# A change to a kernel

A Trainium2 kernel in raw Bass. Each change is traced through the code before it is run; then its result is given, and at the end why.

## The inputs

From the reference program:

~~~python
kernel_name = 'mk_adj_preln_d4_adj_r2_1d2a18'
~~~

The reference program's inputs, by name, type and shape:

~~~text
x: float32 [16, 512, 128]
adj: float32 [512, 512]
L0_gnn_alpha_train: float32 [512]
L0_gnn_w: float32 [128, 128]
L0_gnn_d: float32 [128]
L0_gnn_fc_in_w: float32 [128, 128]
L0_gnn_fc_in_b: float32 [128]
L1_gnn_W: float32 [128, 128]
L1_gnn_a: float32 [256, 1]
L2_gnn_W_lin: float32 [128, 128]
L2_gnn_W_val: float32 [128, 128]
L2_gnn_a: float32 [4, 32]
L2_gnn_W_out: float32 [128, 128]
L2_gnn_src: int32 [256]
L2_gnn_dst: int32 [256]
L3_gnn_Wc: float32 [128, 128]
L3_gnn_bc: float32 [128]
L3_gnn_g1: float32 [128]
L3_gnn_be1: float32 [128]
L3_gnn_Wq: float32 [128, 128]
L3_gnn_Wk: float32 [128, 128]
L3_gnn_Wv: float32 [128, 128]
L3_gnn_Wo: float32 [128, 128]
L3_gnn_bo: float32 [128]
L3_gnn_g2: float32 [128]
L3_gnn_be2: float32 [128]
L3_gnn_W1: float32 [128, 256]
L3_gnn_b1: float32 [256]
L3_gnn_W2: float32 [256, 128]
L3_gnn_b2: float32 [128]
L3_gnn_g3: float32 [128]
L3_gnn_be3: float32 [128]
~~~

## The kernel

This version passes the check below. Parts that the changes do not touch are left out, as marked.

~~~python
from contextlib import ExitStack
from functools import partial
from math import comb
import concourse.bass as bass
from concourse import mybir
F32 = mybir.dt.float32
R32 = mybir.dt.float32r
I32 = mybir.dt.int32
BF16 = mybir.dt.bfloat16
ALU = mybir.AluOpType
ACT = mybir.ActivationFunctionType
AX = mybir.AxisListType.X
B, N, D = 16, 512, 128
P = 128
NT = N // P
H = 4
HD = D // H
E = 256
ET = E // P
HID = 2 * D
EPS = 1e-5
STEPS = 8
DT = 1.0 / STEPS
CB = 4
NCH = B // CB
BLOCKS = 3
# ... lines 27 to 31 left out
NAMES = ["x", "adj", "alpha", "w", "d", "fcw", "fcb", "W1g", "ag", "Wlin", "Wval", "aL2", "Wout", "src", "dst",
         "Wc", "bc", "g1", "be1", "Wq", "Wk", "Wv", "Wo", "bo", "g2", "be2", "W1", "b1", "W2", "b2", "g3", "be3"]
ROWS = ["fcb", "bc", "g1", "be1", "bo", "g2", "be2", "b2", "g3", "be3"]
# ... lines 35 to 40 left out
def build(nc, t_in, out):
    ctx = ExitStack()
    with ctx:
# ... lines 44 to 46 left out
        def sem(name):
            if name not in sems:
                sems[name] = nc.alloc_semaphore(f"{name}_{part[0]}")
            return sems[name]
        bank = [ctx.enter_context(nc.psum_tensor(f"bank{i}", [P, 512], F32)) for i in range(8)]
        x1_dram = nc.dram_tensor("x_after_l0", (B, N, D), F32, kind="Internal").ap()
        x3_dram = nc.dram_tensor("x_after_l2", (B, N, D), F32, kind="Internal").ap()
        res_dram = nc.dram_tensor("attn_residual", (B, N, D), F32, kind="Internal").ap()
        v_dram = nc.dram_tensor("values", (B, N, D), F32, kind="Internal").ap()
# ... lines 56 to 66 left out
        src_rows = sb("src_rows", [P, ET, N])
        seg_bias = sb("seg_bias", [P, ET, E])
        same_src = sb("same_src", [P, ET, E])
        logA = sb("logA", [P, ET])
        W = {n: sb("w_" + n, [P, D]) for n in ["W1g", "Wc", "Wq", "Wk", "Wv", "Wo", "WlinT", "WvalT", "WoutT"]}
        W1 = sb("w_W1", [P, HID])
        W2 = sb("w_W2", [P, 2, D])
        rowv = sb("rowv", [P, len(ROWS), D])
        row = {n: rowv[:, i, :] for i, n in enumerate(ROWS)}
# ... lines 76 to 81 left out
        def row4(name, c=NT):
            return row[name].unsqueeze(1).broadcast_to([P, c, D])
        k = Shared(t_in=t_in, out=out, bank=bank, sem=sem, nodes1=nodes1, row=row, row4=row4, W=W, W1=W1, W2=W2,
                   x1_dram=x1_dram, x3_dram=x3_dram, res_dram=res_dram, v_dram=v_dram, rowv=rowv, b1c=b1c,
                   ident=ident, ones=ones, neg_half=neg_half, lap_hi=lap_hi, lap_lo=lap_lo, mask_gat=mask_gat,
                   mask_att=mask_att, zsplit=zsplit, edge_pick=edge_pick, src_rows=src_rows, seg_bias=seg_bias,
# ... lines 88 to 99 left out
def build_front(nc, k):
    t_in, bank, sem, W, row = k.t_in, k.bank, k.sem, k.W, k.row
    SLOTS = 5
    with ExitStack() as c:
# ... lines 104 to 113 left out
        PT_hi, PT_lo, P2T_hi, P2T_lo = (sb(n, [P, NT, N], R32) for n in ["PT_hi", "PT_lo", "P2T_hi", "P2T_lo"])
        P_row, P2T = (sb(n, [P, NT, N]) for n in ["P_row", "P2T"])
        zs, xres = P_row, P2T
        PT, = early([("PT", [P, NT, N])])
        P3T_hi, P3T_lo = (sb(n, [P, NT, N], R32) for n in ["P3T_hi", "P3T_lo"])
        w_raw, fcw_raw, Wlin_raw, Wval_raw, Wout_raw, wT, wTd, fcb_b, a_rows, junk2, Rp, FR = early(
            [(n, [P, D]) for n in ["raw_w", "raw_fcw", "raw_Wlin", "raw_Wval", "raw_Wout", "wT", "wTd", "fcb_b"]]
            + [(n, [P, 2, D]) for n in ["a_rows", "junk2"]] + [(n, [P, STEPS + 1, D]) for n in ["Rp", "FR"]])
        raw = {"w": w_raw, "fcw": fcw_raw, "Wlin": Wlin_raw, "Wval": Wval_raw, "Wout": Wout_raw}
        Z_hi, Z_lo = (sb(n, [P, NT, CB * D], R32) for n in ["Z_hi", "Z_lo"])
        x0T, U1T, U2T = (sb(n, [P, CB, N]) for n in ["x0T", "U1T", "U2T"])
        UT = [x0T, U1T, U2T]
        xin = [sb(f"l0_x{u}", [P, NT, D]) for u in range(CB)]
        zsplit = k.zsplit
        G = sb("G", [P, STEPS + 1, D])
        bias = sb("l0_bias", [P, BLOCKS, NT, D])
        stats = sb("l0_stats", [P, CB, NT, 6])
        mv = sb("l0_mv", [P, CB, NT, 2])
# ... lines 132 to 138 stand in the diff
        edge_c = sb("edge_c", [P, 2, ET])
        a0e = sb("a0e", [P, ET])
        alpha = sb("alpha_c", [P, NT])
        sg = sb("sg", [P, 5, NT])
        dcol = sb("dcol", [P, 1])
        dclip = sb("dclip", [P, 1])
        fcb_col = sb("fcb_col", [P, 1])
        acol = sb("acol", [P, 1])
        pone = sb("pone", [P, 2, NT])
        ssq = sb("ssq", [P, SQUARINGS])
        nrm = sb("nrm", [P, SQUARINGS])
        vec = sb("vec", [P, 2, NT])
        dots = sb("dots", [P, 2])
        small = sb("small", [P, 2, NT])
        lam = sb("lam", [P, 4])
# ... lines 154 to 156 left out
        step_loads = [
            (raw["w"][:], t_in["w"]), (raw["fcw"][:], t_in["fcw"]),
            (dcol[:], t_in["d"].rearrange("(p o) -> p o", o=1)),
            (fcb_col[:], t_in["fcb"].rearrange("(p o) -> p o", o=1)),
            (raw["Wlin"][:], t_in["Wlin"]), (raw["Wval"][:], t_in["Wval"]), (raw["Wout"][:], t_in["Wout"]),
        ]
        late_loads = [
# ... lines 164 to 180 left out
        def by_batch(ap):
            return ap.rearrange("p (b d) -> p b d", d=D)
# ... lines 183 to 189 left out
        def _(sp):
# ... lines 191 to 203 left out
            for dst, src in late_loads:
                load(dst, src, "late_loaded")
# ... lines 206 to 223 left out
            sp.wait_ge(sem("late_loaded"), 16 * len(late_loads))
        @block.gpsimd
        def _(pool):
            def scale_bias(b):
# ... lines 228 to 230 left out
                nc.gpsimd.tensor_scalar(rs[:, u, 0, :], mv[:, u, :, 1], EPS, None, ALU.add
                                        ).then_inc(sem("x0_vareps"), 1)
                nc.gpsimd.tensor_scalar(rs[:, u, 2, :], mv[:, u, :, 0], -1.0, None, ALU.mult
# ... lines 234 to 238 left out
                nc.gpsimd.tensor_tensor(rs[:, u, 3, :], rs[:, u, 2, :], rs[:, u, 1, :], ALU.mult
# ... lines 240 to 254 left out
            for s in range(NT):
                pool.wait_ge(sem("adjT"), s + 1)
                nc.gpsimd.tensor_tensor(asym[:, s, :], adj[:, s, :], asym[:, s, :], ALU.add).then_inc(sem("asym"), 1)
            for b in range(2, CB):
                scale_bias(b)
            for ch in range(NCH):
                if ch == 0:
                    nc.gpsimd.tensor_scalar(k.mask_gat[:], adj[:], 0.0, -BIG, ALU.is_equal, ALU.mult
                                            ).then_inc(sem("masks"), 1)
                for b in range((ch + 1) * CB, min((ch + 2) * CB, B)):
                    scale_bias(b)
                    pool.wait_ge(sem("bias"), 2 * BLOCKS * NT)
                for t in range(NT):
                    pool.wait_ge(sem(f"l0_res{t}"), 16 * (ch + 1))
                    nc.gpsimd.tensor_tensor(by_batch(xres[:, t, :]), by_batch(xres[:, t, :]),
                                            bias[:, 0, t:t + 1, :].broadcast_to([P, CB, D]), ALU.add
                                            ).then_inc(sem("l0_resb"), 1)
            pool.wait_ge(sem("norm_part"), SQUARINGS)
            nc.gpsimd.tensor_scalar(k.mask_att[:], adj[:], 0.0, MASKED / QK_SCALE, ALU.is_le, ALU.mult
# ... lines 274 to 285 left out
            for e in range(ET):
# ... lines 287 to 290 left out
                nc.gpsimd.tensor_scalar(k.src_rows[:, e, :], node_row[:], edge_c[:, 0, e:e + 1], None,
                                        ALU.is_equal).then_inc(sem("rows"), 1)
            pool.wait_ge(sem("pick"), 2 * NT)
            nc.gpsimd.tensor_tensor(k.edge_pick[:, :, 0:E], pick_s[:], k.edge_pick[:, :, E:].bitcast(F32), ALU.add
                                    ).then_inc(sem("pick"), 1)
        @block.scalar
        def _(act):
            def relu(b):
                u = b % CB
                act.wait_ge(sem("x0_bias"), b + 1)
                for t in range(NT):
                    nc.scalar.activation(xin[u][:, t, :], xin[u][:, t, :], ACT.Relu, scale=rs[:, u, 1, t:t + 1],
                                         bias=rs[:, u, 3, t:t + 1]).then_inc(sem("x0_relu"), 1)
            def split_z(b):
                act.wait_ge(sem("x0_relu"), (b + 1) * NT)
                need(act, sem("u_ready"), 2 * (b - 1))
                nc.scalar.copy(zsplit[:, b % 2, 0, :], xin[b % CB][:].rearrange("p t d -> p (t d)")
                               ).then_inc(sem("z_hi"), 1)
            def keep_x0T(b):
                act.wait_ge(sem("x0_turned"), b + 1)
                nc.scalar.copy(x0T[:, b % CB, :], bank[6][:]).then_inc(sem("x0T"), 1)
            def keep_u1(b):
                act.wait_ge(sem("u_ready"), 2 * b + 1)
                nc.scalar.copy(U1T[:, b % CB, :], bank[4][:]).then_inc(sem("u1T"), 1)
            def z_hi(ch, lev, t):
                act.wait_ge(sem("l0_sum"), (2 * ch + lev) * NT + t + 1)
                if lev == 1:
                    act.wait_ge(sem("l0_level"), (BLOCKS * ch + 2) * NT)
                elif ch:
                    act.wait_ge(sem("l0_level"), BLOCKS * ch * NT)
                nc.scalar.copy(Z_hi[:, t, :], zs[:, t, :]).then_inc(sem("l0_Zhi"), 1)
# ... lines 322 to 324 left out
                                     accum_out=ssq[:, q:q + 1]).then_inc(sem("norm_part"), 1)
            def scale(q, t):
                act.wait_ge(sem("nrm"), q + 1)
                act.wait_ge(sem("square"), NT * q + t + 1)
                nc.scalar.activation(S[(q + 1) % 2][:, t, :], bank[7][:], ACT.Copy, scale=nrm[:, q:q + 1]
                                     ).then_inc(sem("scaled"), 1)
            def aside(slot):
                q, r = squaring(slot)
                if q is None:
                    return
                if r == 0:
                    square_sum(q)
                else:
                    scale(q, r - 1)
            act.wait_ge(sem("alpha_loaded"), 16)
            nc.scalar.activation(sg[:, 0, :], alpha[:], ACT.Exp, scale=-1.0).then_inc(sem("exp_alpha"), 1)
# ... lines 341 to 352 stand in the diff
                relu(b)
            for s in range(NT):
                act.wait_ge(sem("p_square"), s + 1)
                nc.scalar.copy(P2T_hi[:, s, :], bank[4 + s][:]).then_inc(sem("P2T_hi"), 1)
            slot = 0
            for ch in range(NCH):
                for j in range(CB):
                    b = ch * CB + j
                    keep_x0T(b)
                    keep_u1(b)
                    if j < CB - 2:
                        split_z(b + 2)
                    if ch == 0:
                        act.wait_ge(sem("p_cube"), j + 1)
                        nc.scalar.copy(P3T_hi[:, j, :], bank[j][:]).then_inc(sem("P3T_hi"), 1)
                    aside(slot)
                    slot += 1
                for lev in range(BLOCKS):
                    for t in range(NT):
# ... lines 372 to 375 left out
                        if lev == 2 and t < 2 and ch < NCH - 1:
                            split_z((ch + 1) * CB + t)
# ... lines 378 to 383 left out
            nc.scalar.copy(k.lap_hi[:], lap[:]).then_inc(sem("lap_hi"), 1)
            act.wait_ge(sem("edge_weight"), ET)
            act.wait_ge(sem("zeroed"), 5)
            nc.scalar.activation(k.logA[:], a0e[:], ACT.Ln, bias=tiny[:]).then_inc(sem("log_edge"), 1)
        @block.vector
        def _(dve):
# ... lines 390 to 398 left out
            def split_z(b):
                dve.wait_ge(sem("z_hi"), b + 1)
                nc.vector.tensor_tensor(zsplit[:, b % 2, 1, :], xin[b % CB][:].rearrange("p t d -> p (t d)"),
                                        zsplit[:, b % 2, 0, :].bitcast(F32), ALU.subtract).then_inc(sem("z_lo"), 1)
            def keep_u2(b):
                dve.wait_ge(sem("u_ready"), 2 * b + 2)
                nc.vector.tensor_copy(U2T[:, b % CB, :], bank[5][:]).then_inc(sem("u2T"), 1)
            def z_sum(ch, lev, t):
                dve.wait_ge(sem("l0_level"), (BLOCKS * ch + lev) * NT + t + 1)
                nc.vector.tensor_tensor(by_batch(zs[:, t, :]), by_batch(bank[t][:]),
                                        bias[:, BLOCKS - 1 - lev, t:t + 1, :].broadcast_to([P, CB, D]), ALU.add
                                        ).then_inc(sem("l0_sum"), 1)
            def z_low(ch, lev, t):
                dve.wait_ge(sem("l0_Zhi"), (2 * ch + lev) * NT + t + 1)
                nc.vector.tensor_tensor(Z_lo[:, t, :], zs[:, t, :], Z_hi[:, t, :].bitcast(F32), ALU.subtract
                                        ).then_inc(sem("l0_Zlo"), 1)
            def final(ch, t):
                dve.wait_ge(sem("l0_level"), (BLOCKS * (ch + 1) - 1) * NT + t + 1)
                dve.wait_ge(sem("l0_resb"), ch * NT + t + 1)
                nc.vector.tensor_tensor(xres[:, t, :], bank[t][:], xres[:, t, :], ALU.add
                                        ).then_inc(sem(f"l0_final{t}"), 1)
            def aside(slot):
# ... lines 421 to 424 left out
                elif q is None and r == 0:
                    dve.wait_ge(sem("scaled"), SQUARINGS * NT + 1)
                    nc.vector.tensor_reduce(vec[:, 0, :], S[SQUARINGS % 2][:].bitcast(F32), AX, ALU.add
                                            ).then_inc(sem("vec"), 1)
            def step_weights():
                dve.wait_ge(sem("exp_alpha"), 1)
                nc.vector.tensor_scalar(sg[:, 1, :], sg[:, 0, :], 1.0, None, ALU.add).then_inc(sem("sig"), 1)
                dve.wait_ge(sem("sig"), 1)
                nc.vector.reciprocal(sg[:, 2, :], sg[:, 1, :]).then_inc(sem("sig"), 1)
                dve.wait_ge(sem("sig"), 2)
                nc.vector.tensor_scalar(sg[:, 3, :], sg[:, 2, :], DT / 2, None, ALU.mult).then_inc(sem("sig"), 1)
                nc.vector.tensor_scalar(sg[:, 4, :], sg[:, 2, :], -DT / 2, None, ALU.mult).then_inc(sem("sig"), 1)
                dve.wait_ge(sem("sig"), 4)
                dve.wait_ge(sem("adj_loaded"), 16)
                dve.wait_ge(sem("ident_ready"), 1)
                for t in range(NT):
                    nc.vector.tensor_scalar(P_row[:, t, :], adj[:, t, :], sg[:, 3, t:t + 1], None, ALU.mult
                                            ).then_inc(sem("p_row"), 1)
                dve.wait_ge(sem("p_row"), NT)
                for t in range(NT):
                    sl = P_row[:, t, cols(t)]
                    nc.vector.scalar_tensor_tensor(sl, k.ident[:], sg[:, 4, t:t + 1], sl, ALU.mult, ALU.add
                                                   ).then_inc(sem("p_row"), 1)
            def weights():
                dve.wait_ge(sem("step_loaded"), 16 * len(step_loads))
                dve.wait_ge(sem("zeroed"), 5)
                nc.vector.tensor_scalar(dclip[:], dcol[:], 0.0, 1.0, ALU.max, ALU.min).then_inc(sem("dclip"), 1)
                nc.vector.tensor_scalar(fcb_b[:], k.ones[:], fcb_col[:], None, ALU.mult).then_inc(sem("fcb_wide"), 1)
                dve.wait_ge(sem("dclip"), 1)
                dve.wait_ge(sem("weights_turned"), 5)
                nc.vector.tensor_copy(wT[:], bank[0][:, 0:P]).then_inc(sem("wT"), 1)
                nc.vector.tensor_scalar(wTd[:], bank[0][:, 0:P], dclip[:], None, ALU.mult).then_inc(sem("wT"), 1)
# ... lines 457 to 467 stand in the diff
                nc.vector.tensor_copy(P2T[:, s, :], bank[4 + s][:]).then_inc(sem("P2T"), 1)
                nc.vector.tensor_tensor(P2T_lo[:, s, :], bank[4 + s][:], P2T_hi[:, s, :].bitcast(F32), ALU.subtract
                                        ).then_inc(sem("P2T_lo"), 1)
            def p_cubed(s):
                dve.wait_ge(sem("P3T_hi"), s + 1)
                nc.vector.tensor_tensor(P3T_lo[:, s, :], bank[s][:], P3T_hi[:, s, :].bitcast(F32), ALU.subtract
                                        ).then_inc(sem("P3T_lo"), 1)
            def r_first():
                dve.wait_ge(sem("w_eff"), 1)
                nc.vector.tensor_scalar(Rp[:, 1, :], bank[0][:, 0:P], DT, None, ALU.mult
                                        ).then_inc(sem("R_half"), 1)
                nc.vector.tensor_copy(Rp[:, 0, :], k.ident[:]).then_inc(sem("R_half"), 1)
                dve.wait_ge(sem("R_half"), 2)
                nc.vector.scalar_tensor_tensor(Rp[:, 1, :], k.ident[:], 1.0 - DT, Rp[:, 1, :], ALU.mult,
                                               ALU.add).then_inc(sem("R_power"), 1)
            def r_powers(q):
                lo, hi = [(2, 2), (3, 4), (5, 8)][q]
                dve.wait_ge(sem("R_product"), q + 1)
                nc.vector.tensor_copy(Rp[:, lo:hi + 1, :],
                                      bank[2][:, 0:(hi - lo + 1) * D].rearrange("p (k d) -> p k d", d=D)
                                      ).then_inc(sem("R_power"), 1)
            def products_with_r():
                for q in range(2):
                    dve.wait_ge(sem("FR_product"), q + 1)
                    nc.vector.tensor_copy(FR[:, 1 + 4 * q:5 + 4 * q, :],
# ... lines 493 to 523 stand in the diff
                                                       G[:, i, :], ALU.mult, ALU.add).then_inc(sem("G_sum"), 1)
            def attention_vectors():
                dve.wait_ge(sem("late_loaded"), 16 * len(late_loads))
                for q in range(2):
                    nc.vector.tensor_tensor_reduce(junk2[:, q, :], W["W1g"][:], a_rows[:, q, :], 1.0, 0.0, ALU.mult,
                                                   ALU.add, k.gat_a[:, q:q + 1]).then_inc(sem("gat_a"), 1)
                dve.wait_ge(sem("gat_a"), 2)
                nc.vector.tensor_scalar(k.gat_a2b[:], k.ones[:], k.gat_a[:, 1:2], None, ALU.mult
                                        ).then_inc(sem("gat_a"), 1)
                for h in range(H):
                    r = slice(HD * h, HD * h + HD)
                    nc.vector.tensor_copy(k.head_a4[r, h:h + 1], acol[r, :]).then_inc(sem("head_a"), 1)
                    nc.vector.tensor_scalar(k.head_a[r, h, :], k.ones[r, :], acol[r, :], None, ALU.mult
                                            ).then_inc(sem("head_a"), 1)
            def top_eigenvalue():
                dve.wait_ge(sem("A_vec"), 1)
                nc.vector.tensor_copy(vec[:, 1, :], bank[7][:, 0:NT]).then_inc(sem("vec"), 1)
                dve.wait_ge(sem("vec"), 2)
                for q in range(2):
                    nc.vector.tensor_tensor_reduce(small[:, q, :], vec[:, 1, :], vec[:, 1 - q, :], 1.0, 0.0,
                                                   ALU.mult, ALU.add, dots[:, q:q + 1]).then_inc(sem("dots"), 1)
# ... lines 545 to 547 left out
                nc.vector.tensor_tensor(lam[:, 1:2], lam[:, 0:1], bank[7][:, 8:9], ALU.mult).then_inc(sem("lam"), 1)
                dve.wait_ge(sem("lam"), 2)
                nc.vector.tensor_scalar(lam[:, 2:3], lam[:, 1:2], 0.5, 1e-8, ALU.mult, ALU.add).then_inc(sem("lam"), 1)
# ... lines 551 to 553 left out
                nc.vector.tensor_scalar(two_lam[:], lam[:, 3:4], 2.0, None, ALU.mult).then_inc(sem("lam"), 1)
                dve.wait_ge(sem("lam"), 5)
            def laplacian(s):
                dve.wait_ge(sem("adj_returned"), s + 1)
                nc.vector.tensor_scalar(lap[:, s, :], bank[4 + s][:], two_lam[:], None, ALU.mult
                                        ).then_inc(sem("lap"), 1)
            def edge_numbers():
                dve.wait_ge(sem("edge_loaded"), 16 * len(edge_loads))
                nc.vector.tensor_copy(edge_f[:], edge_i[:]).then_inc(sem("edge_f"), 1)
                nc.vector.tensor_copy(edge_c[:], edge_ci[:]).then_inc(sem("edge_f"), 1)
            def edge_weights():
                dve.wait_ge(sem("rows"), 3 * ET)
                for e in range(ET):
                    dve.wait_ge(sem("adj_picked"), e + 1)
                    nc.vector.tensor_tensor_reduce(junk[:, e, :], bank[4 + e][:], dst_rows[:, e, :], 1.0, 0.0,
                                                   ALU.mult, ALU.add, a0e[:, e:e + 1]
# ... lines 570 to 600 stand in the diff
                    b = ch * CB + j
                    if j < CB - 2:
                        split_z(b + 2)
# ... lines 604 to 609 stand in the diff
                    for t in range(NT):
                        if lev < BLOCKS - 1:
                            z_sum(ch, lev, t)
                            if lev == 0 and ch < NCH - 1:
                                statistics((ch + 1) * CB + t)
                            if lev == 0:
                                z_low(ch, lev, t)
                        else:
                            final(ch, t)
                            if t < 2 and ch < NCH - 1:
                                split_z((ch + 1) * CB + t)
                        aside(slot)
                        slot += 1
                        if ch == NCH - 1 and lev == 0 and t == 0:
                            top_eigenvalue()
                        elif ch == NCH - 1 and lev == 0 and t == 1:
                            for s in range(NT):
                                laplacian(s)
                            dve.wait_ge(sem("lap"), NT)
                            for s in range(NT):
                                diagonal = lap[:, s, cols(s)]
                                nc.vector.tensor_tensor(diagonal, diagonal, k.ident[:], ALU.subtract
                                                        ).then_inc(sem("lap"), 1)
                        elif ch == NCH - 1 and lev == 0 and t == 2:
# ... lines 634 to 639 left out
            for e in range(ET):
                nc.vector.tensor_scalar(logAb[:, e, :], k.ones[:], k.logA[:, e:e + 1], None, ALU.mult
                                        ).then_inc(sem("logAb"), 1)
            dve.wait_ge(sem("lap_hi"), 1)
            nc.vector.tensor_tensor(k.lap_lo[:], lap[:], k.lap_hi[:].bitcast(F32), ALU.subtract
# ... lines 645 to 647 left out
            for e in range(ET):
                nc.vector.tensor_tensor(k.seg_bias[:, e, :], k.seg_bias[:, e, :], bank[7][:, 0:E], ALU.add
                                        ).then_inc(sem("seg"), 1)
        @block.tensor
        def _(pe):
# ... lines 653 to 664 left out
            def turn_p():
                pe.wait_ge(sem("p_row"), 2 * NT)
                for s in range(NT):
# ... lines 668 to 670 left out
                    mm.then_inc(sem("p_turned"), 1)
            def p_product(right, s, to, done):
                for t in range(NT):
                    mm = nc.tensor.matmul(bank[to][:], P_row[:, t, cols(s)], right[:, t, :], start=(t == 0),
                                          stop=(t == NT - 1))
                mm.then_inc(sem(done), 1)
# ... lines 677 to 680 left out
            def r_product(q):
                left, lo, hi = [(1, 1, 1), (2, 1, 2), (4, 1, 4)][q]
                pe.wait_ge(sem("R_power"), q + 1)
                nc.tensor.matmul(bank[2][:, 0:(hi - lo + 1) * D], Rp[:, left, :],
# ... lines 685 to 696 left out
            def p_ones():
                pe.wait_ge(sem("p_one"), 1)
                for t in range(NT):
                    for s in range(NT):
                        mm = nc.tensor.matmul(bank[3][:, t:t + 1], PT[:, s, cols(t)], pone[:, 0, s:s + 1],
# ... lines 702 to 709 left out
            def apply_p(b, which):
                hi, lo = [(PT_hi, PT_lo), (P2T_hi, P2T_lo)][which]
# ... lines 712 to 720 left out
            def right_products(ch, lev, t):
                k0 = BLOCKS * (BLOCKS - 1 - lev)
                for b in range(CB):
                    for i in range(BLOCKS):
                        mm = nc.tensor.matmul(bank[t][:, b * D:(b + 1) * D], UT[i][:, b, cols(t)], G[:, STEPS - k0 - i, :],
                                              start=(b == 0 and i == 0),
                                              stop=(lev == 0 and b == CB - 1 and i == BLOCKS - 1))
# ... lines 728 to 742 left out
            def aside(slot):
# ... lines 744 to 750 left out
                elif q is not None:
# ... lines 752 to 764 left out
            def return_adj():
                def free(s):
                    if s == 0:
                        pe.wait_ge(sem("u1T"), B)
                    elif s == 1:
                        pe.wait_ge(sem("u2T"), B)
                    elif s == 2:
                        pe.wait_ge(sem("nrm"), SQUARINGS)
                    else:
                        pe.wait_ge(sem("lam"), 2)
                turn_adj("adj_returned", free)
            def pick_adj():
                pe.wait_ge(sem("pick"), NT)
                pe.wait_ge(sem("lap"), NT)
                for e in range(ET):
                    for t in range(NT):
                        mm = nc.tensor.matmul(bank[4 + e][:], pick_s[:, t, cols(e)], adj[:, t, :],
                                              start=(t == 0), stop=(t == NT - 1))
                    mm.then_inc(sem("adj_picked"), 1)
            pe.wait_ge(sem("adj_loaded"), 16)
            pe.wait_ge(sem("ident_ready"), 1)
# ... lines 786 to 805 stand in the diff
                    b = ch * CB + j
                    need(pe, sem("nrm"), normed[0])
                    turned[0] = b + 1
                    turn_x0(b)
                    for which in range(2):
                        apply_p(b, which)
                    if ch == 0:
                        if j == 0:
                            pe.wait_ge(sem("FR"), 3)
                            pe.wait_ge(sem("gb"), STEPS + 1)
                        p_product(P2T, j, j, "p_cube")
                    aside(slot)
                    slot += 1
                for lev in range(BLOCKS):
                    for t in range(NT):
                        if lev == 0 and t == 0:
# ... lines 822 to 824 left out
                            if ch == 0:
                                pe.wait_ge(sem("G_sum"), STEPS + 1 + sum(STEPS - i for i in range(STEPS)))
# ... lines 827 to 839 left out
                        elif ch == NCH - 1 and lev == 0 and t == 1:
# ... lines 841 to 1101 left out
def build_layers(nc, k):
    bank, sem, W, row4 = k.bank, k.sem, k.W, k.row4
    with ExitStack() as c:
        def sb(name, shape, dt=F32):
            return c.enter_context(nc.sbuf_tensor(name, shape, dt))
        def tile(name):
            return sb(name, [P, NT, D])
# ... lines 1109 to 1117 left out
        h2_hi, h2_lo = sb("h2_hi", [P, NT, D], R32), sb("h2_lo", [P, NT, D], R32)
# ... lines 1119 to 1123 left out
        U = sb("edge_us", [P, ET * D])
# ... lines 1125 to 1127 left out
        h_hi, h_lo = sb("h_hi", [P, NT, D], R32), sb("h_lo", [P, NT, D], R32)
# ... lines 1129 to 1164 left out
        def ln_rstd(pool, tag, n):
            _, mv, rs = ln_mem[tag]
            ready_alone(pool, tag + "_aggr", n, NT, NT)
            nc.gpsimd.tensor_scalar(rs[:, 0, :], mv[:, :, 1], EPS, None, ALU.add).then_inc(sem(tag + "_vareps"), 1)
            ready(pool, tag + "_vareps", n)
            nc.gpsimd.tensor_tensor(rs[:, 1, :], rs[:, 0, :], k.neg_half[:], ALU.pow).then_inc(sem(tag + "_rs"), 1)
        def ln_scale_bias(pool, tag, n):
# ... lines 1172 to 1174 left out
            nc.gpsimd.tensor_scalar(rs[:, 0, :], mv[:, :, 1], EPS, None, ALU.add).then_inc(sem(tag + "_vareps"), 1)
            nc.gpsimd.tensor_scalar(rs[:, 2, :], mv[:, :, 0], -1.0, None, ALU.mult).then_inc(sem(tag + "_vareps"), 1)
# ... lines 1177 to 1179 left out
            nc.gpsimd.tensor_tensor(rs[:, 3, :], rs[:, 2, :], rs[:, 1, :], ALU.mult).then_inc(sem(tag + "_bias"), 1)
        def ln_relu(act, tag, n, src, dst):
            rs = ln_mem[tag][2]
            ready(act, tag + "_bias", n)
            for t in range(NT):
                nc.scalar.activation(dst[:, t, :], src[:, t, :], ACT.Relu, scale=rs[:, 1, t:t + 1],
                                     bias=rs[:, 3, t:t + 1]).then_inc(sem(tag + "_h"), 1)
        def ln_apply(dve, tag, n, src, dst):
            _, mv, rs = ln_mem[tag]
            ready(dve, tag + "_rs", n)
            for t in range(NT):
                nc.vector.tensor_scalar(dst[:, t, :], src[:, t, :], mv[:, t, 0:1], rs[:, 1, t:t + 1], ALU.subtract,
                                        ALU.mult).then_inc(sem(tag + "_normed"), 1)
        def affine_g(pool, tag, n, x, g):
            ready(pool, tag + "_normed", n, NT, NT)
            nc.gpsimd.tensor_tensor(x[:], x[:], row4(g), ALU.mult).then_inc(sem(tag + "_aff"), 1)
        def affine_b(pool, tag, n, x, b):
            ready(pool, tag + "_aff", n, 1, 2)
            nc.gpsimd.tensor_tensor(x[:], x[:], row4(b), ALU.add).then_inc(sem(tag + "_aff"), 1)
# ... lines 1199 to 1263 left out
        def _(pool):
            def gat_low(n, t):
# ... lines 1266 to 1268 left out
                nc.gpsimd.tensor_scalar(gat_V[:, t, :], gat_T[:, t, :], 0.2, gat_small[:, 5, t:t + 1], ALU.mult,
                                        ALU.add).then_inc(sem("gat_low"), 1)
            def ffn_res(n):
                ready(pool, "ffn_xr", n, 16, 16)
                nc.gpsimd.tensor_tensor(xrE[:], xrE[:], row4("bo"), ALU.add).then_inc(sem("ffn_res"), 1)
            def edge_lo(n):
                ready(pool, "edge_hhi", n)
                freed(pool, "edge_gathered", n)
                nc.gpsimd.tensor_tensor(h2_lo[:], h2[:], h2_hi[:].bitcast(F32), ALU.subtract
                                        ).then_inc(sem("edge_hlo"), 1)
            def ffn_b2(n):
                ready(pool, "ffn_turned", n)
                nc.gpsimd.tensor_tensor(y2[:], y2[:], row4("b2"), ALU.add).then_inc(sem("ffn_x2b"), 1)
# ... lines 1282 to 1291 left out
        def _(act):
            def copy(n, dst, src, made, done, last_reader=None, func=ACT.Copy, **kw):
                ready(act, made, n)
                if last_reader:
                    freed(act, last_reader, n)
                nc.scalar.activation(dst, src, func, **kw).then_inc(sem(done), 1)
            def gat_exp(n, t):
                ready(act, "gat_max", n, t + 1, NT)
                nc.scalar.activation(gat_E[:, t, :], gat_V[:, t, :], ACT.Exp, bias=gat_small[:, 4, t:t + 1],
                                     accum_out=gat_small[:, 6, t:t + 1]).then_inc(sem("gat_exp"), 1)
            def gat_eT(n, t):
                freed(act, "gat_pv", n)
                ready(act, "gat_eturn", n, t + 1, NT)
                nc.scalar.copy(gat_ET[:, :, cols(t)], [a0, a1][t % 2][:].rearrange("p (s q) -> p s q", q=P)
                               ).then_inc(sem("gat_eT"), 1)
            def cheb_hi(n):
                ready(act, "cheb_h", n, NT, NT)
                freed(act, "cheb_prop", n)
                nc.scalar.copy(h_hi[:], h3[:]).then_inc(sem("cheb_hhi"), 1)
            def ffn_gelu(n, q):
                freed(act, "ffn_downed", n)
                ready(act, "ffn_up", n, q + 1, 2)
                nc.scalar.activation(mT[:, q, :], [b0, b1][q][:], ACT.Gelu, bias=k.b1c[:, q:q + 1]
# ... lines 1315 to 1318 left out
            def att_exp(n, j):
                ready(act, "att_T", n, j + 1, TILES)
                need(act, sem("att_turn"), n * TILES + j + 1 - RING_E)
                nc.scalar.activation(att_E[:, j % RING_E, :], att_T[:, j % RING_T, :], ACT.Exp, scale=-1.0,
                                     bias=att_small[:, 0, j:j + 1], accum_out=att_small[:, 1, j:j + 1]
                                     ).then_inc(sem("att_exp"), 1)
            def att_copy(n, i):
# ... lines 1326 to 1328 left out
                nc.scalar.copy(att_PT[:, i // NT, :, cols(i % NT)], c2[:].rearrange("p (s q) -> p s q", q=P)
                               ).then_inc(sem("att_pt"), 1)
            run(act, act.Fori, "ACT", {
                "gat_hT": lambda n: copy(n, hTA[:], a0[:], "gat_turned", "gat_hT", "gat_s2", ACT.Relu),
                "gat_wh_out": lambda n: copy(n, flat(WhA), a1[:], "gat_wh", "gat_whs", "gat_pv"),
                "edge_hg": lambda n: copy(n, hg[:], b0[:], "edge_gathered", "edge_hg", "edge_outed"),
                "edge_xz": lambda n: copy(n, xz[:], b1[:, 0:E], "edge_x", "edge_xz", "edge_lcol"),
                "edge_exp": edge_exp,
                "edge_yT": lambda n: copy(n, YT[:], b0[:], "edge_scattered", "edge_yT", "edge_outed"),
                "edge_apply": lambda n: (freed(act, "edge_gathered", n), freed(act, "edge_hlo", n),
                                         ln_relu(act, "edge", n, x2, h2)),
                "edge_hi": lambda n: (ready(act, "edge_h", n, NT, NT),
                                      nc.scalar.copy(h2_hi[:], h2[:]).then_inc(sem("edge_hhi"), 1)),
# ... lines 1342 to 1344 left out
                "cheb_xpT": lambda n: copy(n, xpT[:], c3[:], "cheb_prop", "cheb_xpT", "cheb_v"),
                "cheb_x1T": lambda n: copy(n, x1T[:], c3[:], "x1_turned", "cheb_x1T", "cheb_v"),
                "cheb_qsplit": lambda n: (need(act, sem("parts3"), n * 128),
                                          copy(n, qk_hi[0][:], c3[:], "cheb_q", "q_hi")),
                "cheb_ksplit": lambda n: copy(n, qk_hi[1][:], c3[:], "cheb_k", "k_hi"),
                "cheb_vout": lambda n: (freed(act, "v_stored", n, 16), copy(n, flat(vS), c3[:], "cheb_v", "v_out")),
                "ffn_x2T": lambda n: copy(n, x2T, b0[:], "ffn_turned", "ffn_x2T", "ffn_downed"),
                "ffn_gelu0": lambda n: ffn_gelu(n, 0), "ffn_gelu1": lambda n: ffn_gelu(n, 1),
                "att_spread": lambda n: copy(n, row_scale[:], b1[:], "att_rows", "att_spread", "att_oT"),
# ... lines 1354 to 1358 left out
        def _(dve):
# ... lines 1360 to 1370 left out
            def gat_scores(n, t):
# ... lines 1372 to 1374 left out
                nc.vector.tensor_tensor_reduce(gat_T[:, t, :], a1[:], k.mask_gat[:, t, :], 1.0, -HUGE, ALU.add,
                                               ALU.max, gat_small[:, 1, t:t + 1]).then_inc(sem("gat_T"), 1)
            def gat_row1(n):
# ... lines 1378 to 1380 left out
                nc.vector.tensor_tensor(s[:, 2, :], s[:, 0, :], s[:, 1, :], ALU.add).then_inc(sem("gat_small"), 1)
            def gat_row2(n):
                s = gat_small
                ready(dve, "gat_small", n, 1, 4)
                nc.vector.scalar_tensor_tensor(s[:, 3, :], s[:, 2, :], 0.2, s[:, 2, :], ALU.mult, ALU.max
                                               ).then_inc(sem("gat_small"), 1)
                freed(dve, "gat_low", n, NT)
                nc.vector.tensor_scalar(s[:, 5, :], s[:, 0, :], -0.8, None, ALU.mult).then_inc(sem("gat_small"), 1)
            def gat_row3(n):
# ... lines 1390 to 1392 left out
                nc.vector.tensor_tensor(s[:, 4, :], s[:, 0, :], s[:, 3, :], ALU.subtract
# ... lines 1394 to 1402 left out
            def gat_x2(n, t0):
# ... lines 1404 to 1407 left out
                for t in (t0, t0 + 1):
                    nc.vector.scalar_tensor_tensor(x2[:, t, :], a0[:, cols(t)], gat_small[:, 7, t:t + 1],
                                                   xA[:, t, :], ALU.mult, ALU.add).then_inc(sem("gat_done"), 1)
# ... lines 1411 to 1415 left out
            def edge_z(n):
                ready(dve, "edge_xz", n)
                nc.vector.scalar_tensor_tensor(zT[:], xz[:], 0.2, xz[:], ALU.mult, ALU.max
                                               ).then_inc(sem("edge_z"), 1)
            def edge_max(n, h):
                if h % 2 == 0:
                    ready_alone(dve, "edge_lb", n, h // 2 + 1, 2)
                for e in range(ET):
                    if h * ET + e >= H:
                        ready_alone(dve, "edge_max", n, h * ET + e - H + 1, ET * H)
                    nc.vector.tensor_tensor_reduce(
                        edge_junk[:, (h * ET + e) % H, :], [b0, b1][h // 2][:, (h % 2) * E:(h % 2) * E + E],
                        k.seg_bias[:, e, :], 1.0, -HUGE, ALU.add, ALU.max,
                        edge_small[:, 0, e * H + h:e * H + h + 1]).then_inc(sem("edge_max"), 1)
            def edge_le(n):
                ready(dve, "edge_max", n, ET * H, ET * H)
                ready(dve, "edge_lcol", n)
                for e in range(ET):
                    r = slice(e * H, e * H + H)
                    nc.vector.scalar_tensor_tensor(edge_small[:, 1, r], b0[:, r], k.logA[:, e:e + 1],
                                                   edge_small[:, 0, r], ALU.add, ALU.subtract
# ... lines 1437 to 1440 left out
            def edge_attn(n):
                ready(dve, "edge_rden", n)
                nc.vector.tensor_tensor(edge_small[:, 4, :], edge_small[:, 2, :], edge_small[:, 3, :], ALU.mult
                                        ).then_inc(sem("edge_attn"), 1)
            def edge_u(n):
# ... lines 1446 to 1448 left out
                nc.vector.tensor_tensor(U[:].rearrange("p (g d) -> p g d", d=HD),
                                        b1[:, 0:ET * D].rearrange("p (g d) -> p g d", d=HD),
                                        edge_small[:, 4, :].unsqueeze(2).broadcast_to([P, ET * H, HD]), ALU.mult
                                        ).then_inc(sem("edge_u"), 1)
            def edge_x3(n):
# ... lines 1454 to 1456 left out
                nc.vector.tensor_tensor(flat(x3), b1[:], flat(x2), ALU.add).then_inc(sem("edge_done"), 1)
# ... lines 1458 to 1462 left out
            def cheb_lo(n):
                ready(dve, "cheb_hhi", n)
                freed(dve, "cheb_prop", n)
                nc.vector.tensor_tensor(h_lo[:], h3[:], h_hi[:].bitcast(F32), ALU.subtract
                                        ).then_inc(sem("cheb_hlo"), 1)
            def cheb_y(n):
                ready(dve, "cheb_g", n)
                nc.vector.tensor_tensor(y1[:], c3[:].rearrange("p (t d) -> p t d", d=D), row4("bc"), ALU.add
# ... lines 1471 to 1478 left out
            def cheb_x1(n):
# ... lines 1480 to 1482 left out
                nc.vector.scalar_tensor_tensor(flat(x1), flat(y1), 0.0, flat(h3), ALU.max, ALU.add
                                               ).then_inc(sem("cheb_x1"), 1)
            def split_lo(n, which):
# ... lines 1486 to 1488 left out
                nc.vector.tensor_tensor(qk_lo[which][:], c3[:], qk_hi[which][:].bitcast(F32), ALU.subtract
                                        ).then_inc(sem(name + "_lo"), 1)
            def att_mask(n, j):
                need(dve, sem("att_exp"), n * TILES + j + 1 - RING_T)
                ready_alone(dve, "att_score", n, j + 1, TILES)
                nc.vector.tensor_tensor_reduce(att_T[:, j % RING_T, :], [c0, c1][j % 2][:],
                                               k.mask_att[:, j % NT, :], -QK_SCALE, HUGE, ALU.add, ALU.min,
# ... lines 1496 to 1500 left out
            def att_scale(n):
# ... lines 1502 to 1504 left out
                nc.vector.tensor_tensor(oT[:], b0[:], row_scale[:], ALU.mult).then_inc(sem("att_oT"), 1)
            def ffn_y2(n):
                ready(dve, "ffn_wo", n)
                ready(dve, "ffn_res", n)
                nc.vector.tensor_tensor(flat(y2), b1[:], flat(xrE), ALU.add).then_inc(sem("ffn_y2"), 1)
# ... lines 1510 to 1516 left out
            def ffn_y3(n):
# ... lines 1518 to 1520 left out
                nc.vector.tensor_tensor(flat(y3), b0[:], flat(y2), ALU.add).then_inc(sem("ffn_y3"), 1)
# ... lines 1522 to 1528 left out
            def ffn_final(n):
                ready(dve, "n3_aff", n, 2, 2)
                ready(dve, "ffn_x3", n, 16, 16)
                nc.vector.tensor_tensor(flat(y3), flat(y3), flat(x3E), ALU.add).then_inc(sem("ffn_fin"), 1)
# ... lines 1533 to 1550 left out
        def _(pe):
# ... lines 1552 to 1578 left out
            def gat_eturn(n, t):
# ... lines 1580 to 1582 left out
                elif t == 1:
# ... lines 1584 to 1634 left out
            def edge_scatter(n):
                ready(pe, "edge_u", n)
                for e in range(ET):
                    mm = nc.tensor.matmul(b0[:], U[:, cols(e)], k.src_rows[:, e, :], start=(e == 0),
# ... lines 1639 to 1734 left out
_INS = {"x": "x", "adj": "adj", "alpha": "L0_gnn_alpha_train", "w": "L0_gnn_w", "d": "L0_gnn_d",
        "fcw": "L0_gnn_fc_in_w", "fcb": "L0_gnn_fc_in_b", "W1g": "L1_gnn_W", "ag": "L1_gnn_a",
        "Wlin": "L2_gnn_W_lin", "Wval": "L2_gnn_W_val", "aL2": "L2_gnn_a", "Wout": "L2_gnn_W_out",
        "src": "L2_gnn_src", "dst": "L2_gnn_dst"} | {n: "L3_gnn_" + n for n in NAMES[15:]}
def kernel(**inputs):
# ... lines 1740 to 1744 left out
    for name in NAMES:
        a = np.ascontiguousarray(inputs[_INS[name]])
        arrays["in_" + name] = a
        t_in[name] = nc.dram_tensor("in_" + name, a.shape, mybir.dt.from_np(a.dtype), kind="ExternalInput").ap()
    out = nc.dram_tensor("out_x", (B, N, D), F32, kind="ExternalOutput").ap()
# ... lines 1750 to 1752 left out
~~~

## The check

Each version is built for the chip and then run in the instruction-level simulator with its race detector on. The run must end, and the outputs must be finite and agree with the reference within bounds. A version can fail by a data race, a semaphore race, a deadlock, NaN or inf, wrong values, a read of memory that it has not written, or a refusal by the build. The simulator fills memory that was never written with NaN and refuses most reads of bytes that still belong to an earlier tile.

## Change 1, to the kernel above

~~~diff
--- before.py
+++ after.py
@@ -132,7 +132,8 @@
         rs = sb("l0_rs", [P, CB, 4, NT])
         S = [k.lap_hi, k.lap_lo]
         sqr = k.mask_att[:].rearrange("p t m -> p (t m)")
-        gb = U2T[:].rearrange("p t n -> p (t n)")[:, 0:(STEPS + 1) * D].rearrange("p (k d) -> p k d", d=D)
+        gb = [k.src_rows[:].rearrange("p e n -> p (e n)")[:, i * D:(i + 1) * D] for i in range(STEPS)]
+        gb.append(k.seg_bias[:, 0, 0:D])
         edge_i = sb("edge_i", [P, 2, E], I32)
         node_col = sb("node_col", [P, NT])
         edge_ci = sb("edge_ci", [P, 2, ET], I32)
@@ -341,12 +342,12 @@
             for s in range(NT):
                 act.wait_ge(sem("adj_turned"), s + 1)
                 nc.scalar.copy(asym[:, s, :], bank[4 + s][:]).then_inc(sem("adjT"), 1)
+            for s in range(NT):
+                act.wait_ge(sem("PT"), s + 1)
+                nc.scalar.copy(PT_hi[:, s, :], PT[:, s, :]).then_inc(sem("PT_hi"), 1)
             for b in range(2):
                 relu(b)
                 split_z(b)
-            for s in range(NT):
-                act.wait_ge(sem("p_turned"), s + 1)
-                nc.scalar.copy(PT_hi[:, s, :], bank[4 + s][:]).then_inc(sem("PT_hi"), 1)
             act.wait_ge(sem("asym"), NT)
             nc.scalar.copy(S[0][:], asym[:]).then_inc(sem("scaled"), 1)
             for b in range(2, CB):
@@ -457,11 +458,13 @@
                 for i, n in enumerate(["WlinT", "WvalT", "WoutT"]):
                     nc.vector.tensor_copy(W[n][:], bank[0][:, (i + 1) * P:(i + 2) * P]).then_inc(sem("wT"), 1)
                 nc.vector.tensor_copy(FR[:, 0, :], bank[1][:, 0:P]).then_inc(sem("FR"), 1)
-            def p_turned(s):
+            def keep_p(s):
                 dve.wait_ge(sem("p_turned"), s + 1)
+                nc.vector.tensor_copy(PT[:, s, :], bank[4 + s][:]).then_inc(sem("PT"), 1)
+            def p_low(s):
                 dve.wait_ge(sem("PT_hi"), s + 1)
-                nc.vector.tensor_copy(PT[:, s, :], bank[4 + s][:]).then_inc(sem("PT"), 1)
-                nc.vector.tensor_tensor(PT_lo[:, s, :], bank[4 + s][:], PT_hi[:, s, :].bitcast(F32), ALU.subtract
+                dve.wait_ge(sem("PT"), s + 1)
+                nc.vector.tensor_tensor(PT_lo[:, s, :], PT[:, s, :], PT_hi[:, s, :].bitcast(F32), ALU.subtract
                                         ).then_inc(sem("PT_lo"), 1)
             def p_squared(s):
                 dve.wait_ge(sem("P2T_hi"), s + 1)
@@ -493,31 +496,33 @@
                                           bank[q][:].rearrange("p (k d) -> p k d", d=D)
                                           ).then_inc(sem("FR"), 1)
             def bias_levels():
-                nc.vector.tensor_copy(gb[:, 0, :], row["fcb"]).then_inc(sem("gb"), 1)
+                dve.wait_ge(sem("late_loaded"), 16 * len(late_loads))
+                nc.vector.tensor_copy(gb[0], row["fcb"]).then_inc(sem("gb"), 1)
                 for q in range(2):
                     dve.wait_ge(sem("bR_product"), q + 1)
                     for m in range(4):
                         i = 1 + 4 * q + m
-                        nc.vector.tensor_scalar(gb[:, i, :], bank[2 + q][:, m * D:(m + 1) * D],
+                        nc.vector.tensor_scalar(gb[i], bank[2 + q][:, m * D:(m + 1) * D],
                                                 float(comb(STEPS, i)), None, ALU.mult).then_inc(sem("gb"), 1)
+            def bias_of(m):
                 dve.wait_ge(sem("p_one"), 2)
                 dve.wait_ge(sem("gb"), STEPS + 1)
-                for m in range(1, BLOCKS):
-                    for lev in range(BLOCKS):
-                        if m > 1:
-                            dve.wait_ge(sem("bias"), (lev + 1) * NT)
-                        for t in range(NT):
-                            before = gb[:, STEPS - BLOCKS * lev, :] if m == 1 else bias[:, lev, t, :]
-                            nc.vector.scalar_tensor_tensor(bias[:, lev, t, :], gb[:, STEPS - BLOCKS * lev - m, :],
-                                                           pone[:, m - 1, t:t + 1], before, ALU.mult, ALU.add
-                                                           ).then_inc(sem("bias"), 1)
-            def polynomial():
+                for lev in range(BLOCKS):
+                    if m > 1:
+                        dve.wait_ge(sem("bias"), (lev + 1) * NT)
+                    for t in range(NT):
+                        before = gb[STEPS - BLOCKS * lev] if m == 1 else bias[:, lev, t, :]
+                        nc.vector.scalar_tensor_tensor(bias[:, lev, t, :], gb[STEPS - BLOCKS * lev - m],
+                                                       pone[:, m - 1, t:t + 1], before, ALU.mult, ALU.add
+                                                       ).then_inc(sem("bias"), 1)
+            def polynomial_first():
                 dve.wait_ge(sem("FR"), 3)
                 for i in range(STEPS + 1):
                     nc.vector.tensor_scalar(G[:, i, :], FR[:, i, :], float(comb(STEPS, i)), None,
                                             ALU.mult).then_inc(sem("G_sum"), 1)
+            def polynomial(terms):
                 dve.wait_ge(sem("R_power"), 4)
-                for m in range(STEPS):
+                for m in terms:
                     dve.wait_ge(sem("G_sum"), STEPS + 1 + sum(STEPS - i for i in range(m)))
                     for i in range(m + 1, STEPS + 1):
                         nc.vector.scalar_tensor_tensor(G[:, i, :], Rp[:, m, :], DT * comb(STEPS - i + m, STEPS - i),
@@ -570,31 +575,31 @@
                                                    ).then_inc(sem("edge_weight"), 1)
                 nc.vector.tensor_scalar(k.seg_bias[:], k.same_src[:], BIG, -BIG, ALU.mult, ALU.add
                                         ).then_inc(sem("seg"), 1)
+            step_weights()
+            for s in range(NT):
+                keep_p(s)
+            weights()
+            for s in range(NT):
+                p_low(s)
+            r_first()
             for b in range(2):
                 statistics(b)
-            step_weights()
-            for b in range(2):
-                split_z(b)
-            weights()
-            for s in range(NT):
-                p_turned(s)
             nc.vector.tensor_reduce(pone[:, 0, :], P_row[:], AX, ALU.add).then_inc(sem("p_one"), 1)
-            r_first()
+            r_powers(0)
             for b in range(2, CB):
                 statistics(b)
-            r_powers(0)
             r_powers(1)
             for s in range(2):
                 p_squared(s)
             r_powers(2)
+            for b in range(2):
+                split_z(b)
             for s in range(2, NT):
                 p_squared(s)
             dve.wait_ge(sem("p_ones"), 1)
             nc.vector.tensor_copy(pone[:, 1, :], bank[3][:, 0:NT]).then_inc(sem("p_one"), 1)
             products_with_r()
-            attention_vectors()
             bias_levels()
-            polynomial()
             slot = 0
             for ch in range(NCH):
                 for j in range(CB):
@@ -604,6 +609,16 @@
                     keep_u2(b)
                     if ch == 0:
                         p_cubed(j)
+                        if j == 0:
+                            polynomial_first()
+                            bias_of(1)
+                        elif j == 1:
+                            polynomial(range(2))
+                        elif j == 2:
+                            polynomial(range(2, STEPS))
+                        else:
+                            bias_of(2)
+                            attention_vectors()
                     aside(slot)
                     slot += 1
                 for lev in range(BLOCKS):
@@ -786,20 +801,20 @@
             turn_adj("adj_turned", None)
             turn_weights()
             turn_p()
+            pe.wait_ge(sem("PT"), NT)
+            p_product(PT, 0, 4, "p_square")
             w_eff()
-            pe.wait_ge(sem("PT"), NT)
-            pe.wait_ge(sem("PT_lo"), NT)
-            p_product(PT, 0, 4, "p_square")
+            p_product(PT, 1, 5, "p_square")
             r_product(0)
-            p_product(PT, 1, 5, "p_square")
+            p_product(PT, 2, 6, "p_square")
             r_product(1)
-            p_product(PT, 2, 6, "p_square")
+            p_product(PT, 3, 7, "p_square")
             r_product(2)
-            p_product(PT, 3, 7, "p_square")
             p_ones()
             fc_products()
             bias_products()
             pe.wait_ge(sem("P2T_lo"), NT)
+            pe.wait_ge(sem("PT_lo"), NT)
             slot = 0
             for ch in range(NCH):
                 for j in range(CB):
~~~

### Trace

1. Hunks in order.
 - `gb` moves from a view of `U2T` to eight [P,128] slices of `k.src_rows` plus `k.seg_bias[:, 0, 0:D]`.
 - ACT: the PT_hi copies move before relu and split_z of batches 0 and 1, read `PT` in SBUF instead of banks 4-7, and wait on "PT" instead of "p_turned".
 - DVE: `p_turned` splits into `keep_p` (bank to PT) and `p_low` (PT minus PT_hi).
 - DVE: `bias_levels` gains a "late_loaded" wait. `bias_of(m)`, `polynomial_first` and `polynomial(terms)` are cut out of the old functions.
 - DVE main order: step_weights, keep_p, weights, p_low, r_first, statistics, and so on. `split_z(0..1)` comes later. The bias, polynomial and attention work moves into chunk 0, j=0..3.
 - PE: p_product(PT,0) precedes w_eff, each later square moves ahead of the r_product it used to follow, and the PT_lo wait moves to just before the batch loop.

2. New `gb` shapes. src_rows is [P,2,512], so 1024 columns. Index i=0..7 covers 0:1024 exactly, and gb[8] is 128 of the 256 columns of `k.seg_bias[:, 0]`. That gives nine entries, each [P,128], all fp32 in SBUF. `bias_of(1)` reads gb[8], gb[5], gb[2] and gb[7], gb[4], gb[1]; `bias_of(2)` reads gb[6], gb[3], gb[0]. All nine are written by `bias_levels`: 1 + 4 + 4 = 9 increments, and `dve.wait_ge(sem("gb"), STEPS + 1)` asks for 9. The source of gb[0], `row["fcb"]`, is a DMA load. Its wait used to stand in `attention_vectors` ahead of `bias_levels`, and the added "late_loaded" wait replaces it.

3. Does anything overwrite src_rows or seg_bias while gb lives? Pool writes src_rows only after its chunk loop. Inside that loop, at ch=0, `pool.wait_ge(sem("bias"), 2 * BLOCKS * NT)` asks for 24. bias_of(1) gives 3·4=12 and bias_of(2) another 12, so 24 means every gb read is over. seg_bias is rewritten by DVE itself in edge_weights, after its chunk loop. Uses in omitted lines cannot be seen. The old home, U2T, is now written by keep_u2(0) before bias_of(1), which is harmless because gb has left it.

4. PT split. keep_p(s) waits p_turned s+1 and copies bank 4+s. ACT waits PT s+1 and writes PT_hi. p_low waits both PT_hi s+1 and PT s+1, which covers the same-engine read after write. The banks now have one reader, DVE. PE's `pe.wait_ge(sem("PT"), NT)` therefore suffices before p_product writes bank 4, and also for 5, 6 and 7. The former PT_lo wait there protected bank reads that no longer exist.

5. Is PT overwritten too early? PT is an `early` tensor, 4·512·4 = 8192 bytes, followed by P3T_hi of the same size, so an overlay is likely. P3T_hi is written after p_cube. PE reaches p_cube only after `pe.wait_ge(sem("PT_lo"), NT)`, which implies the PT_hi copies and p_low have finished. The PT squares and p_ones precede it on PE, whose matmuls complete in program order. No overlap in time.

6. The other early group: eight [P,D] of 512 bytes (4096), a_rows and junk2 (2048), Rp and FR (9216), 15360 in total. Z_hi and Z_lo after it take 16384. FR, Rp, a_rows and junk2 are now used later, inside chunk 0. The first Z_hi write needs l0_sum 1, which DVE issues after attention_vectors, and there DVE has waited gat_a 2. z_sum itself needs l0_level, and PE produces that only after G_sum 45. Nothing is clobbered.

7. Polynomial counts. polynomial_first gives 9. range(2): m=0 waits 9, m=1 waits 17. range(2,8): m=2 waits 24, and m=7 waits 9+35=44. The end value is 45, equal to PE's 9+36. R_power reaches 4 from r_first plus three r_powers.

8. Bias read after write on DVE. z_sum(0,0,0) reads bias[:,2], written by bias_of(2) at j=3, with no "bias" wait. The G_sum chain that used to cover this now ends at j=2, before bias_of(2). Is the pair open? attention_vectors follows, and `dve.wait_ge(sem("gat_a"), 2)` waits on DVE instructions issued after the last bias write. The Trainium skill describes VectorE's queue as strict FIFO and says that a semaphore or an intervening DVE op removes the stale read. This wait lies between, so the pair is ordered. For bias_of(2) after bias_of(1), the waits of 4, 8 and 12 are met by the first pass.

9. Banks 0-3. p_cube(0) into bank 0 still waits FR 3 and gb 9, so products_with_r and bias_levels have read banks 0-3. G and bias_of read only SBUF, so moving them behind p_cube does no harm. r_first reads bank 0 after w_eff. The waits inside w_eff, fc_products and bias_products are omitted, but their order against the DVE readers is unchanged.

10. Start-up cycle? ACT: exp, adjT, then PT. DVE: step_weights needs exp_alpha, then keep_p needs p_turned. PE: turn_adj, turn_weights, turn_p. weights() now follows keep_p, so a turn_weights that waited on dclip or fcb_wide would hang. It is omitted; the printed bank reads (w, three L2 matrices, bank 1 into FR[0]) look like transposes of raw loads, which need neither. Pool must raise ident_ready and zeroed before its first scale_bias, because statistics(0) now follows weights(). Those lines are omitted too, and no printed line shows the opposite.

11. Later trips. PE: square 0, w_eff, square 1, r_product(0) (R_power 1), square 2, r_product(1) (R_power 2), square 3, r_product(2) (R_power 3). DVE: r_first, statistics 0-1, p_one, r_powers(0), statistics 2-3, r_powers(1), p_squared 0-1. ACT reaches P2T_hi after relu(3), which needs statistics(3), and that precedes p_squared(0). r_powers(2) then waits R_product 3, which PE reaches without P2T_lo. DVE's split_z(0..1) needs z_hi 1 and 2, already made by ACT, and comes before PE's batch loop. No cycle.

12. Chunk 0. DVE's bias_of(1) needs p_one 2 and gb 9, both made earlier. Work at j=1..3 delays keep_u2 of the next batch but waits on nothing from a later PE step. attention_vectors' outputs are first used in the later layers.

13. Weighing: no printed fault. The riskiest new access is z_sum's read of bias after the late bias_of(2), closed by the gat_a wait of 2. Next is gb in src_rows, closed by pool's wait for bias 24. What remains is in omitted lines: Pool's start-up order and the waits of turn_weights. The forecast is a pass.

Verdict before the run: it passes the check (chance of passing: 82 in 100).

### Result

The version passed the check. It also gave the right result on a Trainium2 chip.

## Why change 1 passed

A near version failed with a data race:

~~~text
RaceCondition: Single-core race (core 0)
READ(rowv) without proper synchronization with prior op WRITE(rowv) that updates late_loaded_start to 64, but this READ only waited on late_loaded_start >= 0. The prior op is SDMA packets on HWDGE queue of SP (qSPDynamicHW) engines 0,1,2,3,4,5,6,7,8,9,10,11,12,13,14,15 (#16 on engine 0).
Prior Instruction I-68 :  SP DMACopy out=[dt.float32@rowv_set:[[1280, 128], [1, 128]]] in=[dt.float32@in_fcb_set:[[0, 128], [1, 128]]] queue=qSPDynamicHW mode=Copy oob_is_err=True cce_op=AluOpType.bypass single_packet=False ant_dge_precooked=True  update:S[late_loaded_start]+=16
[cut]
~~~

From that version to this one:

~~~diff
--- before.py
+++ after.py
@@ -497,4 +497,5 @@
                                           ).then_inc(sem("FR"), 1)
             def bias_levels():
+                dve.wait_ge(sem("late_loaded"), 16 * len(late_loads))
                 nc.vector.tensor_copy(gb[0], row["fcb"]).then_inc(sem("gb"), 1)
                 for q in range(2):
@@ -618,8 +619,7 @@
                         else:
                             bias_of(2)
+                            attention_vectors()
                     aside(slot)
                     slot += 1
-                if ch == 1:
-                    attention_vectors()
                 for lev in range(BLOCKS):
                     for t in range(NT):
~~~

The version could most easily have broken at the read of a DMA-loaded row. `bias_levels` copies `row["fcb"]`, a slice of `rowv` that SP's `load(dst, src, "late_loaded")` fills. In the kernel before the change, `attention_vectors()` ran just before `bias_levels()`, and its first line, the wait on "late_loaded", covered that copy. The change moves `attention_vectors()` into chunk 0, behind the copy. What keeps the order is the added first line of `bias_levels`: `dve.wait_ge(sem("late_loaded"), 16 * len(late_loads))`.

The near version lacked that line. Its message names `READ(rowv)`, which "only waited on late_loaded_start >= 0", against I-68, the copy from `in_fcb` that brings the semaphore to 64. The reader is likely the `gb[0]` copy. The other edit, which moves `attention_vectors()` from `ch == 1` to chunk 0, still leaves it after `bias_levels()`, so it cannot close this race.

The deciding rule comes from the message, and the Trainium skill's DMA page agrees: only the full completion count says that the data has landed. Waiting for exactly 64 would not be sound either, since several loads share the semaphore; the line waits for the total of all of them.

The trace in hindsight. The forecast was right. Step 2 decided it: it names the lost `attention_vectors` wait and the line that replaces it, though step 13 ranks the `bias` read and `gb` in `src_rows` as riskier. Recounted: nine `gb` entries, 12 + 12 = 24 "bias" increments, "G_sum" waits 9, 17, 24 and 44 with end value 45, and 15360 and 16384 bytes. Steps 5 and 6 rest on a guessed overlay; steps 9, 10 and 12 rest on left-out lines (waits in `w_eff` and `turn_weights`, Pool's start-up, later uses). The pass settles the start-up hang doubt of step 10 and shows that no race was reported on the overlaid buffers.

To carry over. When a function that opens with a DMA wait is moved later on its engine's queue, list every read that now runs before it and check that each read of a loaded tensor is still behind a wait for the full total.
